# A change to a kernel

A Trainium2 kernel in Tile. Each change is traced through the code before it is run; then its result is given, and at the end why.

## The inputs

From the reference program:

~~~python
kernel_name = 'mk_recurrent_d2_jaxref_r8_99eb28'
~~~

The reference program's inputs, by name, type and shape:

~~~text
L0_attn_x: float32 [1, 2048, 128]
L0_attn_w_qkv: float32 [128, 384]
L0_attn_w_out: float32 [128, 128]
L0_attn_b_out: float32 [128]
L0_attn_gamma: float32 [128]
L0_attn_beta: float32 [128]
L0_ffn_attention_mask: float32 [4, 1, 512, 512]
L0_ffn_position_ids: int32 [4, 512]
L0_ffn_router_w: float32 [128, 1]
L0_ffn_router_b: float32 [1]
L0_ffn_wq: float32 [128, 128]
L0_ffn_wk: float32 [128, 128]
L0_ffn_wv: float32 [128, 128]
L0_ffn_wo: float32 [128, 128]
L0_ffn_w1: float32 [128, 512]
L0_ffn_w2: float32 [512, 128]
L0_ffn_ln1: float32 [128]
L0_ffn_ln2: float32 [128]
L1_attn_W_Q: float32 [16, 128, 64]
L1_attn_W_K: float32 [16, 128, 64]
L1_attn_W_V: float32 [16, 128, 64]
L1_attn_W_O: float32 [16, 64, 128]
L1_attn_b_Q: float32 [16, 64]
L1_attn_b_K: float32 [16, 64]
L1_attn_b_V: float32 [16, 64]
L1_attn_b_O: float32 [128]
L1_ffn_w_gate: int32 [384, 128]
L1_ffn_w_up: int32 [384, 128]
L1_ffn_w_down: int32 [128, 384]
~~~

## The kernel

This version passes the check below. Parts that the changes do not touch are left out, as marked.

~~~python
import math
from contextlib import ExitStack
from fractions import Fraction
import concourse.bass as bass
import concourse.tile as tile
from concourse import mybir
from concourse._compat import with_exitstack
from concourse.masks import make_identity
F32 = mybir.dt.float32
F32R = mybir.dt.float32r
BF16 = mybir.dt.bfloat16
I32 = mybir.dt.int32
U32 = mybir.dt.uint32
AF = mybir.ActivationFunctionType
ALU = mybir.AluOpType
AX = mybir.AxisListType
PSUM = bass.MemoryType.PSUM
DRAM = bass.MemoryType.DRAM
P = 128
S = 2048
D = 128
NC = S // P
NQ = S // 512
H = 16
HD0 = 8
G = 4
KSEL = 256
KC = KSEL - 1
SM = 512
NP = 8
NHB = 3
NS = 6
NEG = -1.0e30
MAGIC = 1.5 * 2.0**23
TWO_PI = 2 * Fraction(
    31415926535897932384626433832795028841971693993751, 10**49
)
def _parts(value, bits, n):
    out = []
    for _ in range(n):
        lsb = Fraction(2) ** (math.frexp(float(value))[1] - bits)
        part = round(value / lsb) * lsb
        out.append(float(part))
        value -= part
    return out
# ... lines 46 to 51 left out
):
    nc = tc.nc
    ctx.enter_context(nc.allow_non_contiguous_dma(reason="small weights and rows of sums"))
    const = ctx.enter_context(tc.tile_pool(name="const", bufs=1))
    small = ctx.enter_context(tc.tile_pool(name="small", bufs=4))
    ident = const.tile([P, P], F32, name="ident")
    make_identity(nc, ident)
    ident_b = const.tile([P, P], BF16, name="ident_b")
    nc.vector.tensor_copy(ident_b, ident)
    def row_load(name, n):
        t = const.tile([P, n], F32, name=f"row_{name}")
        nc.sync.dma_start(out=t, in_=a[name].partition_broadcast(P))
        return t
    def rsqrt(dst, v, n):
        y = small.tile([P, n], F32, tag="rs_y")
        t = small.tile([P, n], F32, tag="rs_t")
        nc.scalar.activation(y, v, AF.Sqrt)
        nc.vector.reciprocal(y, y)
        nc.vector.tensor_tensor(t, y, y, ALU.mult)
        nc.vector.tensor_tensor(t, t, v, ALU.mult)
        nc.vector.tensor_scalar(t, t, -0.5, 1.5, ALU.mult, ALU.add)
        nc.vector.tensor_tensor(dst, y, t, ALU.mult)
    def layernorm(src, dst, n):
        st = small.tile([P, n, 6], F32, tag="ln_st")
        mv = small.tile([P, n, 2], F32, tag="ln_mv")
# ... lines 77 to 79 left out
        v = small.tile([P, n], F32, tag="ln_v")
        r = small.tile([P, n], F32, tag="ln_r")
# ... lines 82 to 87 left out
    xin = const.tile([P, NC, D], F32, name="xin")
    xn1T = const.tile([P, S], F32, name="xn1T")
# ... lines 90 to 94 left out
def transposed(nc, psum, ident, src, dst, tag):
    t = psum.tile([P, 4, P], F32, tag=tag, bufs=NS)
    for i, s in enumerate(src):
        nc.tensor.transpose(t[:, i, :], s, ident)
    n = len(src)
    nc.vector.tensor_copy(dst, t[:, :n, :].rearrange("p a b -> p (a b)"))
@with_exitstack
def layer0(ctx, tc, a, const, small, ident, xin, xn1T, row_load, rsqrt, layernorm):
    nc = tc.nc
    keep = ctx.enter_context(tc.tile_pool(name="l0", bufs=1))
    ps = ctx.enter_context(tc.tile_pool(name="l0_ps", bufs=2, space=PSUM))
    w_qkv = keep.tile([P, 4, G, 3, HD0], F32, name="w_qkv")
# ... lines 107 to 109 left out
    w_k = keep.tile([P, G, 4, 4, HD0], F32, name="w_k")
    w_q = keep.tile([P, G, 4, 4, HD0], F32, name="w_q")
    for i in range(4):
        for t, dst in ((1, w_k), (0, w_q)):
# ... lines 114 to 116 left out
    prow = keep.tile([P, 1], I32, name="prow")
    nc.gpsimd.iota(prow, pattern=[[0, 1]], base=0, channel_multiplier=1)
    lows = []
    for n, bit in (("k", 16), ("q", 8)):
        b = small.tile([P, 1], I32, tag="low_bit")
        nc.vector.tensor_scalar(b, prow, bit, None, ALU.bitwise_and)
        f = keep.tile([P, 1], F32, name=f"low_{n}")
# ... lines 124 to 126 left out
    w_v = keep.tile([P, H, HD0], F32, name="w_v")
    nc.gpsimd.tensor_copy(w_v, w_qkv[:, :, :, 2, :].rearrange("p a b d -> p (a b) d"))
    wo_pad = keep.tile([P, G, D], F32, name="wo_pad")
# ... lines 130 to 136 left out
    router_w = keep.tile([P, 1], F32, name="router_w")
    nc.scalar.dma_start(out=router_w, in_=a["router_w"])
    router_b = row_load("router_b", 1)
    spread = keep.tile([4, P], F32, name="spread")
    nc.gpsimd.memset(spread, 1.0)
    for lo, step in ((0, 1), (31, -1)):
# ... lines 143 to 146 left out
    xne = keep.tile([P, NC, 132], F32, name="xne")
    xnT = keep.tile([P, S], F32, name="xnT")
# ... lines 149 to 154 left out
    g0 = keep.tile([P, NC, D], F32, name="g0")
    rb = ctx.enter_context(tc.tile_pool(name="rb", bufs=1))
    rw = ctx.enter_context(tc.tile_pool(name="rw", bufs=2))
    dram = ctx.enter_context(tc.tile_pool(name="rb_dram", bufs=1, space=DRAM))
    at = ctx.enter_context(tc.tile_pool(name="at", bufs=1))
    aw = ctx.enter_context(tc.tile_pool(name="aw", bufs=2))
# ... lines 161 to 169 left out
):
    nc = tc.nc
    scale = 1.0 / math.sqrt(HD0)
    KB = (P, KC - P)
    def bank(shape):
        return ps.tile(shape, F32, tag="s", bufs=NS, name="t")
    wqkv = rb.tile([P, 3, D], F32, name="r_wqkv")
    for t, n in enumerate(("wq", "wk", "wv")):
        nc.sync.dma_start(out=wqkv[:, t, :], in_=a[n])
    wo = rb.tile([P, D], F32, name="r_wo")
    nc.sync.dma_start(out=wo, in_=a["wo"])
    w1 = rb.tile([P, 512], F32, name="r_w1")
    nc.sync.dma_start(out=w1, in_=a["w1"])
    w2 = rb.tile([P, 4, D], F32, name="r_w2")
# ... lines 184 to 186 left out
    pos = rb.tile([P, NC], I32, name="r_pos")
    nc.sync.dma_start(out=pos, in_=a["pos"])
    tok = rb.tile([P, 512], F32, name="tok")
# ... lines 190 to 193 left out
    before = rb.tile([P, P], F32, name="before")
# ... lines 195 to 199 left out
    last = rb.tile([P, P], F32, name="last")
# ... lines 201 to 210 left out
    rwb = rb.tile([P, P], F32, name="rwb")
    nc.vector.tensor_copy(rwb, router_w.to_broadcast([P, P]))
    wrow = rb.tile([P, S], F32, tag="wrow_qkT", name="wrow")
# ... lines 214 to 219 left out
    wcol = rb.tile([P, NC], F32, name="wcol")
    for i in range(NQ):
        own = rw.tile([P, 4, P], F32, tag="own")
# ... lines 223 to 231 left out
    junk = rb.tile([P, S], BF16, tag="junk_mrows", name="junk")
    cnt = rb.tile([P, 3, NC], F32, name="cnt")
# ... lines 234 to 236 left out
        lo = c * P
# ... lines 238 to 252 left out
    rank = rb.tile([P, NC], F32, name="rank")
    nc.vector.tensor_reduce(rank, cnt.rearrange("p a c -> p c a"), AX.X, ALU.add)
    xs = rb.tile([P, 2, 131], F32, name="xs")
    xs_ps = ps.tile([P, 2, 131], F32, tag="acc1", bufs=1, name="xs_ps")
    nc.vector.memset(xs_ps, 0.0)
    for c in range(NC):
        hot = rw.tile([P, KSEL], F32, tag="hot", bufs=2)
# ... lines 260 to 269 left out
    thr = small.tile([P, 1], F32, tag="thr")
# ... lines 271 to 273 left out
    unsel = rb.tile([P, NC], F32, name="unsel")
    nc.vector.tensor_scalar(unsel, wcol, thr, None, ALU.is_le)
    clamped = small.tile([P, 2], F32, tag="clamped")
    nc.vector.tensor_scalar(clamped, xs[:, :, 129], float(SM - 1), None, ALU.min)
    idx = rb.tile([P, 2], U32, name="idx")
    nc.vector.tensor_copy(idx, clamped)
    mcols = rb.tile([P, 2, SM], F32, tag="mcols_f1", name="mcols")
# ... lines 281 to 285 left out
    mrows = rb.tile([P, 4, KSEL], F32, tag="junk_mrows", name="mrows")
# ... lines 287 to 291 left out
    mdram = dram.tile([SM, KSEL], F32, name="mdram")
    nc.sync.dma_start(out=mdram.rearrange("(i p) k -> p i k", p=P), in_=mrows)
    msel = rb.tile([P, 2, KSEL], F32, name="msel")
# ... lines 295 to 300 left out
    inv = rb.tile([P, 4], F32, name="inv")
    for i in range(4):
        nc.gpsimd.memset(inv[:, i : i + 1], 10000.0 ** (-i / 4.0))
    ang = rb.tile([P, 2, 4], F32, name="ang")
# ... lines 305 to 311 left out
    C = _parts(big, 7, 6)
    T = _parts(TWO_PI, 12, 3)
    def turns(dst, src, period):
        nc.vector.tensor_scalar(dst, src, 1.0 / float(period), MAGIC, ALU.mult, ALU.add)
        nc.vector.tensor_scalar(dst, dst, MAGIC, None, ALU.subtract)
    def take(dst, k, part):
        nc.vector.scalar_tensor_tensor(dst, k, -part, dst, ALU.mult, ALU.add)
    k1 = rb.tile([P, 8], F32, name="k1")
    k2 = rb.tile([P, 2, 8], F32, name="k2")
    two = rb.tile([P, 2, 8], F32, name="two")
# ... lines 322 to 341 left out
    sincos = rb.tile([P, 2, 2, 4], F32, name="sincos")
    nc.scalar.activation(sincos.rearrange("p t b i -> p t (b i)"), two, AF.Sin)
    def rmsnorm(src, gain, dst):
        sq = rw.tile([P, 2, D], F32, tag="sq", bufs=1)
        ss = small.tile([P, 2], F32, tag="ss")
# ... lines 347 to 350 left out
        v = small.tile([P, 2], F32, tag="rms_v")
        rr = small.tile([P, 2], F32, tag="rms_r")
# ... lines 353 to 359 left out
    hn = rb.tile([P, 2, D], F32, tag="hn", name="hn")
    rmsnorm(xs, ln1, hn)
    hnT = rb.tile([P, KSEL], F32, tag="turned", name="hnT")
    transposed(nc, ps, ident, [hn[:, 0, :], hn[:, 1, :]], hnT, "s")
    yield
    v = rb.tile([P, 2, D], F32, name="r_v")
    qkT = rb.tile([P, 2, G, KSEL], F32, tag="wrow_qkT", name="qkT")
    for b in range(2):
# ... lines 368 to 372 left out
        qkv = rw.tile([P, 3 * D], F32, tag="qkv", bufs=1)
        nc.scalar.copy(qkv, t)
        nc.gpsimd.tensor_copy(v[:, b, :], qkv[:, 2 * D :])
        qk = rw.tile([P, 2 * H, 32], F32, tag="qk", bufs=1)
        nc.gpsimd.memset(qk, 0.0)
        heads = qkv[:, : 2 * D].rearrange("p (h d) -> p h d", d=HD0)
        lo, hi = heads[:, :, 0:4], heads[:, :, 4:8]
        sin = sincos[:, 0, b, :].unsqueeze(1).to_broadcast([P, 2 * H, 4])
        cos = sincos[:, 1, b, :].unsqueeze(1).to_broadcast([P, 2 * H, 4])
        u = rw.tile([P, 2 * H, 4], F32, tag="rope")
# ... lines 383 to 385 left out
        u = rw.tile([P, 2 * H, 4], F32, tag="rope")
# ... lines 387 to 389 left out
        for s in range(2):
            t = bank([P, G, P])
            for g in range(G):
                h0 = s * H + 4 * g
                nc.tensor.transpose(
                    t[:, g, :], qk[:, h0 : h0 + 4, :].rearrange("p h d -> p (h d)"), ident
                )
            nc.scalar.copy(qkT[:, s, :, b * P : (b + 1) * P], t)
        yield
    total = rb.tile([P, 2, H], F32, name="total")
    rtot = rb.tile([P, 2, H], F32, name="rtot")
    o = rb.tile([P, 2, D], F32, name="r_o")
    pr, prT = {}, {}
    def head_scores(h):
        g, j = h // 4, h % 4
        rows = slice(32 * j, 32 * j + HD0)
        t = bank([P, 2, KSEL])
        for b in range(2):
            nc.tensor.matmul(
                t[:, b, :], qkT[rows, 0, g, b * P : (b + 1) * P], qkT[rows, 1, g, :],
                start=True, stop=True,
            )
        sc = rw.tile([P, 2, KC], F32, tag="sc")
        nc.vector.scalar_tensor_tensor(
            sc, t[:, :, :KC], scale, msel[:, :, :KC], ALU.mult, ALU.add
        )
        top = small.tile([P, 2], F32, tag="top")
        nc.vector.tensor_reduce(top, sc, AX.X, ALU.max, negate=True)
        p = pr[h] = rw.tile([P, 2, KSEL], F32, tag="pr", name="pr")
        nc.gpsimd.memset(p[:, :, KC:], 0.0)
# ... lines 420 to 424 left out
    def head_turned(h):
        t = bank([P, 2, 2, P])
        for b in range(2):
            for kb in range(2):
                nc.tensor.transpose(t[:, b, kb, :], pr[h][:, b, kb * P : (kb + 1) * P], ident)
        prT[h] = rw.tile([P, 2, 2, P], F32, tag="prT", bufs=3, name="prT")
        nc.vector.tensor_copy(prT[h], t)
    def heads_weighed(hs):
        lo, n = hs[0], len(hs)
        t = bank([P, 2, n, HD0])
        for h in hs:
            for b in range(2):
                for kb in range(2):
                    m = KB[kb]
                    nc.tensor.matmul(
                        t[:, b, h - lo, :],
                        prT[h][:m, b, kb, :],
                        v[:m, kb, h * HD0 : (h + 1) * HD0],
                        start=(kb == 0),
                        stop=(kb == 1),
                    )
        nc.vector.reciprocal(rtot[:, :, lo : lo + n], total[:, :, lo : lo + n])
        nc.vector.tensor_tensor(
            o[:, :, lo * HD0 : (lo + n) * HD0].rearrange("p b (h d) -> p b h d", d=HD0),
            t,
            rtot[:, :, lo : lo + n].unsqueeze(3).to_broadcast([P, 2, n, HD0]),
            ALU.mult,
        )
    for h in range(H + 3):
        if h >= 4 and h % 2 == 0:
            heads_weighed([h - 4, h - 3])
        if 2 <= h < H + 2:
# ... lines 457 to 460 left out
    oT = rb.tile([P, KSEL], F32, tag="turned", name="oT")
    transposed(nc, ps, ident, [o[:, 0, :], o[:, 1, :]], oT, "s")
    yield
    t = bank([P, 2, D])
    for b in range(2):
        nc.tensor.matmul(t[:, b, :], oT[:, b * P : (b + 1) * P], wo, start=True, stop=True)
    y = rb.tile([P, 2, D], F32, name="r_y")
    nc.vector.tensor_tensor(y, t, xs[:, :, 0:D], ALU.add)
    yield
    hn2 = rb.tile([P, 2, D], F32, tag="hn", name="hn2")
    rmsnorm(y, ln2, hn2)
    hn2T = rb.tile([P, KSEL], F32, tag="turned", name="hn2T")
    transposed(nc, ps, ident, [hn2[:, 0, :], hn2[:, 1, :]], hn2T, "s")
    yield
    f1 = rb.tile([P, 4, KSEL], F32, tag="mcols_f1", name="f1")
    for i in range(2):
        t = bank([P, 2, KSEL])
        for f in range(2):
            fb = 2 * i + f
            nc.tensor.matmul(
                t[:, f, :], w1[:, fb * P : (fb + 1) * P], hn2T, start=True, stop=True
            )
        nc.scalar.activation(f1[:, 2 * i : 2 * i + 2, :], t, AF.Gelu_apprx_tanh)
    yield
    t = bank([P, 2, D])
    for b in range(2):
        for fb in range(4):
# ... lines 488 to 490 left out
            )
    nc.vector.tensor_tensor(y, y, t, ALU.add)
    proc = rb.tile([P, 2, D], F32, name="proc")
    for b in range(2):
        nc.vector.tensor_scalar(proc[:, b, :], y[:, b, :], xs[:, b, 128:129], None, ALU.mult)
    yield
    at = small.tile([P, 2, NQ], F32, tag="at")
    for i in range(NQ):
        nc.vector.tensor_scalar(at[:, :, i], xs[:, :, 129], 512.0 * i, None, ALU.subtract)
    for i in range(NQ):
        place = [rw.tile([P, 512], F32, tag="own", name=f"place{b}") for b in range(2)]
        for b in range(2):
            nc.vector.tensor_scalar(place[b], tok, at[:, b, i : i + 1], None, ALU.is_equal)
        t = bank([P, 4, D])
        for c4 in range(4):
            for b in range(2):
                n = KB[b]
                nc.tensor.matmul(
                    t[:, c4, :], place[b][:n, c4 * P : (c4 + 1) * P], proc[:n, b, :],
                    start=(b == 0), stop=(b == 1),
                )
        for c4 in range(4):
            c = 4 * i + c4
            nc.vector.scalar_tensor_tensor(
                g0[:, c, :], xne[:, c, 0:D], unsel[:, c : c + 1], t[:, c4, :],
                ALU.mult, ALU.add,
            )
        gi = g0[:, 4 * i : 4 * i + 4, :]
        nc.scalar.activation(gi, gi, AF.Silu)
        yield
def relu_attention(
    tc, at, aw, small, ps, ident, weights, lows, wo_pad, spread, b_out, gamma, beta,
    xin, xne, xnT, g0, xn1T, layernorm, routed,
):
# ... lines 525 to 528 left out
    def split(dst, t, low):
        high = aw.tile([P, 512], F32R, tag="high")
        nc.scalar.copy(high, t)
        nc.vector.scalar_tensor_tensor(dst, high, low, t, ALU.mult, ALU.add)
    def bank(shape):
        return ps.tile(shape, F32, tag="s", bufs=NS, name="t")
    kT = at.tile([P, G, S], F32R, name="kT")
    va = at.tile([P, NC, H, HD0 + 1], F32, name="va")
    nc.gpsimd.memset(va[:, :, :, HD0 : HD0 + 1], 1.0)
    next(routed)
    for i in range(NQ):
        for g in range(G):
            t = bank([P, 512])
            nc.tensor.matmul(
                t, w_k[:, g, :, :, :].rearrange("p a b d -> p (a b d)"),
                xnT[:, 512 * i : 512 * i + 512], start=True, stop=True,
            )
            split(kT[:, g, 512 * i : 512 * i + 512], t, low_k)
    wv = w_v.rearrange("p h d -> p (h d)")
    for i in range(NQ):
        t = bank([P, 4, P])
        for n in range(4):
            c = 4 * i + n
            nc.tensor.matmul(t[:, n, :], xnT[:, c * P : (c + 1) * P], wv, start=True, stop=True)
        nc.scalar.copy(
            va[:, 4 * i : 4 * i + 4, :, 0:HD0], t.rearrange("p c (h d) -> p c h d", d=HD0)
        )
    last = [None]
    def in_turn(ins):
        if last[0] is not None:
            tc.add_manual_dep(
                ins.ins, last[0].name,
                mybir.DependencyInfo(mybir.DependencyClass.NoSync, mybir.DependencyReason.DATA),
                reason="the order of the steps",
            )
        last[0] = ins.ins
    acc = [ps.tile([P, 512], F32, tag="acc0", bufs=1, name="acc0"), None]
    nc.vector.memset(acc[0], 0.0)
    qTs, on = {}, {}
    def queries(qc):
        for g in range(G):
            t = bank([P, 512])
            w = w_q[:, g, :, :, :].rearrange("p a b d -> p (a b d)")
            nc.tensor.matmul(t, w, xnT[:, 512 * qc : 512 * qc + 512], start=True, stop=True)
            qTs[qc, g] = aw.tile([P, 512], F32R, tag="qT", bufs=5, name=f"qT_{qc}_{g}")
            split(qTs[qc, g], t, low_q)
    def scores(n, busy):
        qc, g, kb = n // 64, n // 16 % 4, n % 16
        r = []
        for j in range(4):
            rows = slice(32 * j, 32 * j + 32)
            t = bank([P, 512])
            in_turn(nc.tensor.matmul(
                t, kT[rows, g, kb * P : (kb + 1) * P], qTs[qc, g][rows, :],
                start=True, stop=True,
            ))
            rt = aw.tile([P, 512], F32, tag="relu", bufs=8, name="rt")
            if (9 * (4 * n + j) % 16 < 9) if busy == 0 else (j + 1) % 4 >= busy - 1:
                nc.scalar.activation(rt, t, AF.Relu, scale=scale)
            else:
                nc.vector.tensor_scalar(rt, t, scale, 0.0, ALU.mult, ALU.max)
            r.append(rt)
        return r
    def products(n, r):
        g, kb = n // 16 % 4, n % 16
        for j in range(4):
            in_turn(nc.tensor.matmul(
                acc[g % 2][32 * j : 32 * j + HD0 + 1, :],
                va[:, kb, 4 * j + g, :],
                r[j],
                start=(kb == 0),
                stop=(kb == NC - 1),
            ))
    def sums_of(qc, g):
        if g == 0:
            on[qc] = aw.tile([P, G, 512], F32, tag="on", bufs=1, name=f"on_{qc}")
        nc.scalar.copy(on[qc][:, g, :], acc[g % 2])
        sums = small.tile([P, 16], F32, tag="sums")
        for j in range(4):
            nc.sync.dma_start(
                out=sums[32 * j : 32 * j + 32, :],
                in_=on[qc][32 * j + HD0 : 32 * j + HD0 + 1, g, :],
            )
        nc.vector.tensor_scalar(sums, sums, 1e-6, None, ALU.add)
        nc.vector.reciprocal(sums, sums)
        rinv = aw.tile([4, 512], F32, tag="rinv", bufs=1, name="rinv")
        nc.sync.dma_start(out=rinv, in_=sums)
        return rinv
    def divided(qc, g, rinv):
        t = bank([P, 512])
        nc.tensor.matmul(t, spread, rinv, start=True, stop=True)
        nc.vector.tensor_tensor(on[qc][:, g, :], on[qc][:, g, :], t, ALU.mult)
    def gated(qc):
        t = bank([P, 4, D])
        for c4 in range(4):
            for g in range(G):
                nc.tensor.matmul(
                    t[:, c4, :], on[qc][:, g, c4 * P : (c4 + 1) * P], wo_pad[:, g, :],
                    start=(g == 0), stop=(g == G - 1),
                )
        cs = slice(4 * qc, 4 * qc + 4)
        y = aw.tile([P, 4, D], F32, tag="y", bufs=1)
        nc.vector.tensor_tensor(y, t, xne[:, cs, 0:D], ALU.add)
        nc.vector.tensor_tensor(y, y, b_out.unsqueeze(1).to_broadcast([P, 4, D]), ALU.add)
        yl = [y[:, c, :] for c in range(4)]
        layernorm(yl, yl, 4)
        nc.vector.tensor_tensor(y, y, gamma.unsqueeze(1).to_broadcast([P, 4, D]), ALU.mult)
        nc.vector.tensor_tensor(y, y, beta.unsqueeze(1).to_broadcast([P, 4, D]), ALU.add)
        nc.vector.tensor_tensor(y, y, g0[:, cs, :], ALU.mult)
        nc.vector.tensor_tensor(xin[:, cs, :], y, xin[:, cs, :], ALU.add)
        layernorm([xin[:, 4 * qc + c, :] for c in range(4)], yl, 4)
        transposed(nc, ps, ident, yl, xn1T[:, 512 * qc : 512 * qc + 512], "s")
    n_steps = NQ * G * NC
    todo = {}
    def plan(n, f, *args):
        todo.setdefault(min(n, n_steps + 1), []).append((f, args))
    queries(0)
    for qc in range(1, NQ):
        plan(64 * qc - 12, queries, qc)
    going = True
    held = None
    for n in range(n_steps + 1):
        if going:
            going = next(routed, "end") != "end"
        if n == 13:
            acc[1] = ps.tile([P, 512], F32, tag="acc1", bufs=1, name="acc1")
            nc.vector.memset(acc[1], 0.0)
        r = scores(n, 0 if not going else 1 if n < 13 else 2) if n < n_steps else None
        if held is not None:
            products(*held)
            m = held[0]
            if m % 16 == 15:
                qc, g = m // 64, m // 16 % 4
                rinv = sums_of(qc, g)
                plan(m + 6, divided, qc, g, rinv)
                if g == G - 1:
                    plan(m + 8, gated, qc)
        held = (n, r)
        for f, args in todo.pop(n, []):
            f(*args)
    for f, args in todo.pop(n_steps + 1, []):
        f(*args)
@with_exitstack
def layer1(ctx, tc, a, const, small, ident, ident_b, x1, xn1T, row_load, out):
    nc = tc.nc
    lw = ctx.enter_context(tc.tile_pool(name="l1", bufs=1))
    ps = ctx.enter_context(tc.tile_pool(name="l1_ps", bufs=2, space=PSUM))
    HID = NHB * P
    W = {}
    for n in ("W_Q", "W_K", "W_V"):
        W[n] = lw.tile([P, NP * P], F32, name=f"w_{n}")
        nc.sync.dma_start(out=W[n], in_=a[n])
    nc.vector.tensor_scalar(W["W_Q"], W["W_Q"], 0.125, None, ALU.mult)
    W_O = lw.tile([P, NP, D], F32, name="w_W_O")
    nc.sync.dma_start(out=W_O, in_=a["W_O"].rearrange("n p m -> p n m"))
    b_q = lw.tile([P, NP], F32, name="b_q")
    nc.sync.dma_start(out=b_q, in_=a["b_Q"])
    nc.vector.tensor_scalar(b_q, b_q, 0.125, None, ALU.mult)
    b_k = lw.tile([P, NP], F32, name="b_k")
    nc.sync.dma_start(out=b_k, in_=a["b_K"])
    b_v = row_load("b_V", NP * P)
    b_o = row_load("b_O", D)
    g1 = lw.tile([P, NC, D], F32, name="g1")
    acc = lw.tile([P, NC, D], F32, name="acc")
    mask_q = lw.tile([P, P], F32, name="mask_q")
# ... lines 694 to 699 left out
    fw = tc.tile_pool(name="l1_f", bufs=1)
    f_pool = fw.__enter__()
    for n, shape in (("w_gate", [P, HID]), ("w_up", [P, HID]), ("w_down", [P, NHB, D])):
        wi = f_pool.tile(shape, I32, tag="wi")
        src = a[n] if n != "w_down" else a[n].rearrange("(b p) m -> p b m", p=P)
        nc.sync.dma_start(out=wi, in_=src)
        ffn[n] = f_pool.tile(shape, F32, name=f"f_{n}")
        nc.vector.tensor_scalar(ffn[n], wi, 1.0 / 127.0, None, ALU.mult)
    for i in range(NQ):
        cols = slice(512 * i, 512 * i + 512)
        hT = f_pool.tile([P, NHB, 512], F32, tag="hT")
        for hb in range(NHB):
            hs = slice(hb * P, (hb + 1) * P)
            t = ps.tile([P, 2, 512], F32, tag="s")
            nc.tensor.matmul(t[:, 0, :], ffn["w_gate"][:, hs], xn1T[:, cols], start=True, stop=True)
            nc.tensor.matmul(t[:, 1, :], ffn["w_up"][:, hs], xn1T[:, cols], start=True, stop=True)
            nc.scalar.activation(hT[:, hb, :], t[:, 0, :], AF.Silu)
            nc.vector.tensor_tensor(hT[:, hb, :], hT[:, hb, :], t[:, 1, :], ALU.mult)
        t = ps.tile([P, 4, D], F32, tag="m", bufs=1)
        for c4 in range(4):
            for hb in range(NHB):
                nc.tensor.matmul(
                    t[:, c4, :], hT[:, hb, c4 * P : (c4 + 1) * P], ffn["w_down"][:, hb, :],
                    start=(hb == 0), stop=(hb == NHB - 1),
                )
        nc.scalar.activation(g1[:, 4 * i : 4 * i + 4, :], t, AF.Silu)
    fw.__exit__(None, None, None)
    wk = ctx.enter_context(tc.tile_pool(name="l1_w", bufs=2))
    K, V, Q, M, Z, ZS, WIDE = {}, {}, {}, {}, {}, {}, {}
    z = ps.tile([P, 2, 2, P], F32, tag="z", bufs=1, name="z")
    def half(e):
        return slice(64 * e, 64 * e + 64)
    def bank():
        return ps.tile([P, 4, P], F32, tag="m", bufs=1, name="m")
    def keys(pr, i):
        ws = slice(pr * P, (pr + 1) * P)
        h, lo = i // 2, 512 * (i % 2)
        if lo == 0:
            for e in range(2):
                K[pr, h, e] = wk.tile([P, 1024], F32R, tag="k", bufs=6, name=f"k_{pr}_{h}_{e}")
        t = bank().rearrange("p a b -> p (a b)")
        nc.tensor.matmul(
            t, W["W_K"][:, ws], xn1T[:, 512 * i : 512 * i + 512], start=True, stop=True
        )
        parts = []
        for e in range(2):
            k = K[pr, h, e][:, lo : lo + 512]
            parts.append((k[half(1 - e), :], t[half(e), :], b_k[half(e), pr : pr + 1], k[half(e), :]))
        return split(parts)
    def split(parts):
        for low, t, b, high in parts:
            nc.scalar.activation(high, t, AF.Identity, bias=b)
        def later():
            for low, t, b, high in parts:
                nc.vector.scalar_tensor_tensor(low, t, b, high, ALU.add, ALU.subtract)
        return later
    def values(pr, i):
        ws = slice(pr * P, (pr + 1) * P)
        h, lo = i // 2, 4 * (i % 2)
        if lo == 0:
            V[pr, h] = wk.tile([P, 8, P], F32, tag="v", bufs=3, name=f"v_{pr}_{h}")
        t = bank()
        for c4 in range(4):
            c = 4 * i + c4
            nc.tensor.matmul(
                t[:, c4, :], xn1T[:, c * P : (c + 1) * P], W["W_V"][:, ws], start=True, stop=True
            )
        def later():
            nc.vector.tensor_tensor(
                V[pr, h][:, lo : lo + 4, :], t,
                b_v[:, ws].unsqueeze(1).to_broadcast([P, 4, P]), ALU.add,
            )
        return later
    def queries(pr, qc):
        ws = slice(pr * P, (pr + 1) * P)
        t = bank().rearrange("p a b -> p (a b)")
        nc.tensor.matmul(
            t, W["W_Q"][:, ws], xn1T[:, 512 * qc : 512 * qc + 512], start=True, stop=True
        )
        parts = []
        for e in range(2):
            q = Q[pr, qc, e] = wk.tile([P, 2, 512], F32R, tag="q", bufs=6, name=f"q_{pr}_{qc}_{e}")
            parts.append((q[half(e), 1, :], t[half(e), :], b_q[half(e), pr : pr + 1], q[half(e), 0, :]))
        low = split(parts)
        def later():
            low()
            for e in range(2):
                q = Q[pr, qc, e]
                nc.sync.dma_start(
                    out=q[half(1 - e), :, :].bitcast(F32), in_=q[half(e), :, :].bitcast(F32)
                )
        return later
    def scores(pr, c, h, e):
        qc, c4 = c // 4, c % 4
        q, k = Q[pr, qc, e], K[pr, h, e]
        n = min(1024, (c + 1) * P - 1024 * h)
        if (pr, qc) not in M:
            M[pr, qc] = wk.tile([P, 2, 4, 2], F32, tag="tops", bufs=3, name=f"tops_{pr}_{qc}")
            Z[pr, qc] = wk.tile([P, 2, 4, 2], F32, tag="sums", bufs=3, name=f"sums_{pr}_{qc}")
        t = ps.tile([P, 1024], F32, tag="s", name="t")
        top = M[pr, qc][:, h, c4, e : e + 1]
        def step(lo, part):
            hi = min(lo + 512, n)
            nc.tensor.matmul(
                t[:, lo:hi], q[:, part, c4 * P : (c4 + 1) * P], k[:, lo:hi],
                start=(part == 0), stop=(part == 1),
            )
        def maximum():
            if h == c // 8:
                nc.vector.tensor_tensor(t[:, n - P : n], t[:, n - P : n], mask_q, ALU.add)
            nc.vector.tensor_reduce(top, t[:, :n], AX.X, ALU.max, negate=True)
        steps = [(step, (lo, part)) for lo in range(0, n, 512) for part in range(2)]
        return steps, maximum, (t, n, top)
    def exponentials(pr, c, h, e, t, n, top):
        p = wk.tile([P, 1024], F32, tag="p", bufs=4, name="p")
        nc.scalar.activation(
            p[:, :n], t[:, :n], AF.Exp, bias=top,
            accum_out=Z[pr, c // 4][:, h, c % 4, e : e + 1],
        )
        return [p[:, lo : lo + P] for lo in range(0, n, P)]
    def turned(pt, ci, ex, kbs, copy):
        n = len(kbs)
        t = ps.tile([P, 4, P], F32, tag="t", name="t")
        def step(i):
            nc.tensor.transpose(t[:, i, :], ex[kbs[i]], ident)
        def evicted():
            copy(pt[:, kbs[0] : kbs[0] + n, ci, :], t[:, :n, :])
        return [(step, (i,)) for i in range(n)], evicted
    def weigh(pr, c0, h, slot, pts):
        n0 = min(8, c0 + 1 - 8 * h)
        n1 = min(8, c0 + 2 - 8 * h)
        def step(kb):
            lo = 0 if kb < n0 else 1
            for e in range(2):
                nc.tensor.matmul(
                    z[half(e), slot, lo:2, :], V[pr, h][:, kb, half(e)], pts[e][:, kb, lo:2, :],
                    start=(kb == 0), stop=(kb >= n0 - 1), skip_group_check=(kb >= n0),
                )
        return [(step, (kb,)) for kb in range(n1)]
    def halves(qc):
        return 1 + qc // 2
    def ratios(pr, qc):
        m = M[pr, qc].rearrange("p h c e -> p h (c e)")
        least = small.tile([P, 1, 8], F32, tag="least", name="least")
        nc.vector.tensor_tensor(least, m[:, 0:1, :], m[:, 1:2, :], ALU.min)
        nc.vector.tensor_tensor(m, least.to_broadcast([P, 2, 8]), m, ALU.subtract)
        nc.scalar.activation(m, m, AF.Exp)
    def shares(pr, qc):
        n = halves(qc)
        m = M[pr, qc].rearrange("p h c e -> p h (c e)")
        s = Z[pr, qc].rearrange("p h c e -> p h (c e)")
        if n == 2:
            nc.vector.tensor_tensor(s, s, m, ALU.mult)
            nc.vector.tensor_tensor(s[:, 0, :], s[:, 0, :], s[:, 1, :], ALU.add)
        nc.vector.reciprocal(s[:, 0, :], s[:, 0, :])
        if n == 2:
            nc.vector.tensor_tensor(m, s[:, 0:1, :].to_broadcast([P, 2, 8]), m, ALU.mult)
            s = m
        for h in range(n):
            w = WIDE[pr, qc, h] = wk.tile([P, 8, 64], F32, tag="wide", name="wide")
            nc.gpsimd.tensor_copy(w, s[:, h, :].unsqueeze(2).to_broadcast([P, 8, 64]))
    def divided(pr, qc, h):
        t = bank()
        w = WIDE[pr, qc, h].rearrange("p (c e) d -> p c (e d)", e=2)
        for c4 in range(4):
            nc.tensor.transpose(t[:, c4, :], w[:, c4, :], ident)
        def later():
            nc.vector.tensor_tensor(ZS[pr, qc, h], ZS[pr, qc, h], t, ALU.mult)
        return later
    def output(pr, qc):
        n = halves(qc)
        t = bank()
        for c4 in range(4):
            for h in range(n):
                nc.tensor.matmul(
                    t[:, c4, :], ZS[pr, qc, h][:, c4, :], W_O[:, pr, :],
                    start=(h == 0), stop=(h == n - 1),
                )
        def later():
            cs = slice(4 * qc, 4 * qc + 4)
            base = b_o.unsqueeze(1).to_broadcast([P, 4, D]) if pr == 0 else acc[:, cs, :]
            nc.vector.tensor_tensor(acc[:, cs, :], t, base, ALU.add)
            if pr == NP - 1:
                res = wk.tile([P, 4, D], F32, tag="res", bufs=1, name="res")
                nc.vector.tensor_tensor(res, acc[:, cs, :], g1[:, cs, :], ALU.mult)
                nc.vector.tensor_tensor(res, res, x1[:, cs, :], ALU.add)
                nc.sync.dma_start(out=out.rearrange("(c p) d -> p c d", p=P)[:, cs, :], in_=res)
        return later
    def four(c0, h):
        return [(c0 + ci, h, e) for e in range(2) for ci in range(2)]
    order = []
    for many, few in (((4, 0), (0, 0)), ((6, 0), (2, 0)), ((8, 0), (8, 1)), ((10, 0), (10, 1))):
        for x in zip(four(*many), four(*few)):
            order += x
    for c0, h in ((12, 0), (14, 0), (12, 1), (14, 1)):
        order += four(c0, h)
    per = len(order)
    rows = [(pr, *x) for pr in range(NP) for x in order]
    ahead = []
    for pr in range(NP):
        first = pr * per
        for row, f, i in (
            (-14, keys, 0), (-11, keys, 1), (-8, values, 0), (-6, values, 1),
            (-10, queries, 0), (-4, queries, 1), (2, keys, 2), (4, keys, 3),
            (6, queries, 2), (8, values, 2), (10, values, 3), (22, queries, 3),
        ):
            ahead.append((first + row, f, (pr, i)))
    ahead.sort(key=lambda x: x[0])
    while ahead[0][0] < 0:
        _, f, args = ahead.pop(0)
        f(*args)()
    pts, slots, left, todo, made = {}, {}, {}, [], {}
    for r, (pr, c, h, e) in enumerate(rows):
        left[pr, c // 2, h] = left.get((pr, c // 2, h), 0) + 1
        left[pr, c // 4] = left.get((pr, c // 4), 0) + 1
    ends = sorted({max(r for r, x in enumerate(rows) if (x[0], x[1] // 2, x[2]) == key)
                   for key in left if len(key) == 3})
    n_slots, after, later = 0, [], None
    def run(steps):
        for f, args in steps:
            f(*args)
    def mixed(a, b):
        return a + b
    r = 0
    with tc.manual_schedule(
        engines={mybir.EngineType.PE, mybir.EngineType.Activation, mybir.EngineType.DVE}
    ):
        while r < len(rows) + 2 or todo or after or later:
            row = rows[r] if r < len(rows) else None
            old = rows[r - 2] if 2 <= r < len(rows) + 2 else None
            s_steps, t_steps, t2_steps = [], [], []
            if row:
                s_steps, maximum, made[r] = scores(*row)
            if old:
                pr, c, h, e = old
                key, ci = (pr, c // 2, h), c % 2
                nb = min(8, c + 1 - 8 * h)
                small_row = min(8, c // 2 * 2 + 2 - 8 * h) <= 4
                if (*key, e) not in pts:
                    pts[(*key, e)] = wk.tile(
                        [P, 4 if small_row else 8, 2, P], F32,
                        tag="pt4" if small_row else "pt8", bufs=4, name="pt",
                    )
                pt = pts[(*key, e)]
                ex = made.pop(r - 2)
                on_act = nb > 4 or r % 4 < 2
                t_steps, evicted = turned(
                    pt, ci, ex, list(range(min(nb, 4))),
                    nc.scalar.copy if on_act else nc.vector.tensor_copy,
                )
            v_steps = []
            if todo:
                share = -(-len(todo) // max(1, due + 1 - r))
                v_steps, todo = todo[:share], todo[share:]
            run(mixed(s_steps, t_steps))
            if row:
                maximum()
            if later:
                later()
                later = None
            if old:
                evicted()
            if row:
                made[r] = exponentials(*row, *made[r])
            if old and nb > 4:
                t2_steps, evicted = turned(pt, ci, ex, list(range(4, nb)), nc.vector.tensor_copy)
            run(mixed(v_steps, t2_steps))
            if t2_steps:
                evicted()
            if old:
                left[key] -= 1
                if not left[key]:
                    due = min((x + 2 for x in ends if x > r), default=r + 4)
                    slot = n_slots % 2
                    n_slots += 1
                    todo += weigh(pr, c // 2 * 2, h, slot, (pts[(*key, 0)], pts[(*key, 1)]))
                    def kept(pr=pr, c0=c // 2 * 2, h=h, slot=slot, r=r):
                        qc = c0 // 4
                        if (pr, qc, h) not in ZS:
                            ZS[pr, qc, h] = wk.tile([P, 4, P], F32, tag="zs", bufs=5, name="zs")
                        lo = c0 % 4
                        nc.scalar.copy(ZS[pr, qc, h][:, lo : lo + 2, :], z[:, slot, :, :])
                        left[pr, qc] -= 4
                        if not left[pr, qc]:
                            if halves(qc) == 2:
                                after.append((ratios, (pr, qc)))
                            after.append((shares, (pr, qc)))
                            for i in range(halves(qc)):
                                after.append((divided, (pr, qc, i)))
                            after.append((output, (pr, qc)))
                    todo.append((kept, ()))
            if after:
                f, args = after.pop(0)
                later = f(*args)
            elif ahead and ahead[0][0] <= r:
                _, f, args = ahead.pop(0)
                later = f(*args)
            r += 1
def kernel(**inputs):
    import numpy as np
    import concourse.bacc as bacc
    from concourse.bass_utils import run_bass_kernel_spmd
    v = {n: np.asarray(x) for n, x in inputs.items()}
    at_most = np.minimum(np.arange(S), SM - 1)
    given = {
        "x": v["L0_attn_x"][0],
        "w_qkv": v["L0_attn_w_qkv"],
        "w_out": v["L0_attn_w_out"],
        "b_out": v["L0_attn_b_out"],
        "gamma": v["L0_attn_gamma"],
        "beta": v["L0_attn_beta"],
        "maskT": v["L0_ffn_attention_mask"][0, 0].T,
        "pos": v["L0_ffn_position_ids"][0][at_most].reshape(NC, P).T,
        "router_w": v["L0_ffn_router_w"],
        "router_b": v["L0_ffn_router_b"],
        "wq": v["L0_ffn_wq"],
        "wk": v["L0_ffn_wk"],
        "wv": v["L0_ffn_wv"],
        "wo": v["L0_ffn_wo"],
        "w1": v["L0_ffn_w1"],
        "w2": v["L0_ffn_w2"],
        "ln1": v["L0_ffn_ln1"],
        "ln2": v["L0_ffn_ln2"],
        "W_Q": v["L1_attn_W_Q"].transpose(1, 0, 2).reshape(D, -1),
        "W_K": v["L1_attn_W_K"].transpose(1, 0, 2).reshape(D, -1),
        "W_V": v["L1_attn_W_V"].transpose(1, 0, 2).reshape(D, -1),
        "W_O": v["L1_attn_W_O"].reshape(NP, P, D),
        "b_Q": v["L1_attn_b_Q"].reshape(NP, P).T,
        "b_K": v["L1_attn_b_K"].reshape(NP, P).T,
        "b_V": v["L1_attn_b_V"].reshape(-1),
        "b_O": v["L1_attn_b_O"],
        "w_gate": v["L1_ffn_w_gate"].T,
        "w_up": v["L1_ffn_w_up"].T,
        "w_down": v["L1_ffn_w_down"].T,
    }
    nc = bacc.Bacc("TRN2", target_bir_lowering=False, num_devices=1)
    arrays, aps = {}, {}
    for name, x in given.items():
        x = np.ascontiguousarray(x)
        arrays[f"in_{name}"] = x
        aps[name] = nc.dram_tensor(
            f"in_{name}", x.shape, mybir.dt.from_np(x.dtype), kind="ExternalInput"
        ).ap()
    out = nc.dram_tensor("out_0", (S, D), F32, kind="ExternalOutput").ap()
    with tile.TileContext(nc) as tc:
        mixed_layers_kernel(tc, aps, out)
    r = run_bass_kernel_spmd(nc, [arrays], core_ids=[0])
    return r.results[0]["out_0"].reshape(1, S, D)
~~~

## The check

Each version is built for the chip and then run in the instruction-level simulator with its race detector on. The run must end, and the outputs must be finite and agree with the reference within bounds. A version can fail by a data race, a semaphore race, a deadlock, NaN or inf, wrong values, a read of memory that it has not written, or a refusal by the build. The simulator fills memory that was never written with NaN and refuses most reads of bytes that still belong to an earlier tile. Tile gives a tile its slot at its first write; tiles of one tag take their slots in the order in which the code first writes them, while other ready work may be reordered; a deadlock over slots is found when the kernel is built.

## Change 1, to the kernel above

~~~diff
--- before.py
+++ after.py
@@ -794,8 +794,8 @@
         q, k = Q[pr, qc, e], K[pr, h, e]
         n = min(1024, (c + 1) * P - 1024 * h)
         if (pr, qc) not in M:
-            M[pr, qc] = wk.tile([P, 2, 4, 2], F32, tag="tops", bufs=3, name=f"tops_{pr}_{qc}")
-            Z[pr, qc] = wk.tile([P, 2, 4, 2], F32, tag="sums", bufs=3, name=f"sums_{pr}_{qc}")
+            M[pr, qc] = wk.tile([P, 2, 4, 2], F32, tag="tops", bufs=6, name=f"tops_{pr}_{qc}")
+            Z[pr, qc] = wk.tile([P, 2, 4, 2], F32, tag="sums", bufs=6, name=f"sums_{pr}_{qc}")
         t = ps.tile([P, 1024], F32, tag="s", name="t")
         top = M[pr, qc][:, h, c4, e : e + 1]
         def step(lo, part):
@@ -865,16 +865,15 @@
             nc.tensor.transpose(t[:, c4, :], w[:, c4, :], ident)
         def later():
             nc.vector.tensor_tensor(ZS[pr, qc, h], ZS[pr, qc, h], t, ALU.mult)
+            if h:
+                nc.vector.tensor_tensor(ZS[pr, qc, 0], ZS[pr, qc, 0], ZS[pr, qc, 1], ALU.add)
         return later
     def output(pr, qc):
-        n = halves(qc)
         t = bank()
         for c4 in range(4):
-            for h in range(n):
-                nc.tensor.matmul(
-                    t[:, c4, :], ZS[pr, qc, h][:, c4, :], W_O[:, pr, :],
-                    start=(h == 0), stop=(h == n - 1),
-                )
+            nc.tensor.matmul(
+                t[:, c4, :], ZS[pr, qc, 0][:, c4, :], W_O[:, pr, :], start=True, stop=True
+            )
         def later():
             cs = slice(4 * qc, 4 * qc + 4)
             base = b_o.unsqueeze(1).to_broadcast([P, 4, D]) if pr == 0 else acc[:, cs, :]
@@ -893,107 +892,117 @@
             order += x
     for c0, h in ((12, 0), (14, 0), (12, 1), (14, 1)):
         order += four(c0, h)
-    per = len(order)
-    rows = [(pr, *x) for pr in range(NP) for x in order]
+    per = len(order) // 2
+    turns = [
+        [(pr, *order[i]), (pr, *order[i + 1])] for pr in range(NP) for i in range(0, 2 * per, 2)
+    ]
     ahead = []
     for pr in range(NP):
-        first = pr * per
-        for row, f, i in (
-            (-14, keys, 0), (-11, keys, 1), (-8, values, 0), (-6, values, 1),
-            (-10, queries, 0), (-4, queries, 1), (2, keys, 2), (4, keys, 3),
-            (6, queries, 2), (8, values, 2), (10, values, 3), (22, queries, 3),
+        for turn, f, i in (
+            (-9, queries, 0), (-8, keys, 0), (-7, keys, 1), (-6, queries, 1), (-4, values, 0),
+            (-2, values, 1), (0, keys, 2), (1, keys, 3), (2, queries, 2), (4, values, 2),
+            (6, values, 3), (9, queries, 3),
         ):
-            ahead.append((first + row, f, (pr, i)))
+            ahead.append((pr * per + turn, f, (pr, i)))
     ahead.sort(key=lambda x: x[0])
     while ahead[0][0] < 0:
         _, f, args = ahead.pop(0)
         f(*args)()
-    pts, slots, left, todo, made = {}, {}, {}, [], {}
-    for r, (pr, c, h, e) in enumerate(rows):
-        left[pr, c // 2, h] = left.get((pr, c // 2, h), 0) + 1
-        left[pr, c // 4] = left.get((pr, c // 4), 0) + 1
-    ends = sorted({max(r for r, x in enumerate(rows) if (x[0], x[1] // 2, x[2]) == key)
-                   for key in left if len(key) == 3})
-    n_slots, after, later = 0, [], None
-    def run(steps):
-        for f, args in steps:
-            f(*args)
-    def mixed(a, b):
-        return a + b
-    r = 0
+    left, last = {}, {}
+    for r, rows in enumerate(turns):
+        for pr, c, h, e in rows:
+            for key in ((pr, c // 2, h), (pr, c // 4)):
+                left[key] = left.get(key, 0) + 1
+                last[key] = r
+    ends = sorted({r for key, r in last.items() if len(key) == 3})
+    pts, ex, todo, done, after, later = {}, {}, [], [], [], []
+    n_slots, due, r, waited = 0, 0, 0, 0
+    def blocks(pr, c, h, e):
+        key = (pr, c // 2, h)
+        nb = min(8, c + 1 - 8 * h)
+        few = min(8, c // 2 * 2 + 2 - 8 * h) <= 4
+        if (*key, e) not in pts:
+            pts[(*key, e)] = wk.tile(
+                [P, 4 if few else 8, 2, P], F32, tag="pt4" if few else "pt8", bufs=4, name="pt"
+            )
+        x = ex.pop((pr, c, h, e))
+        return [(pts[(*key, e)], c % 2, x, lo, min(4, nb - lo)) for lo in range(0, nb, 4)]
+    def turned(items, i0):
+        out = []
+        for i, (pt, ci, x, lo, n) in enumerate(items):
+            t = ps.tile([P, 4, P], F32, tag="t", name="t")
+            for k in range(n):
+                nc.tensor.transpose(t[:, k, :], x[lo + k], ident)
+            copy = (nc.scalar.copy, nc.vector.tensor_copy)[(i + i0) % 2]
+            out.append((copy, pt[:, lo : lo + n, ci, :], t[:, :n, :]))
+        return out
+    def evicted(items):
+        for copy, dst, t in items:
+            copy(dst, t)
+    def kept(pr, c0, h, slot):
+        qc = c0 // 4
+        if (pr, qc, h) not in ZS:
+            ZS[pr, qc, h] = wk.tile([P, 4, P], F32, tag="zs", bufs=5, name="zs")
+        nc.scalar.copy(ZS[pr, qc, h][:, c0 % 4 : c0 % 4 + 2, :], z[:, slot, :, :])
+        left[pr, qc] -= 4
+        if not left[pr, qc]:
+            if halves(qc) == 2:
+                after.append((ratios, (pr, qc)))
+            after.append((shares, (pr, qc)))
+            for i in range(halves(qc)):
+                after.append((divided, (pr, qc, i)))
+            after.append((output, (pr, qc)))
     with tc.manual_schedule(
         engines={mybir.EngineType.PE, mybir.EngineType.Activation, mybir.EngineType.DVE}
     ):
-        while r < len(rows) + 2 or todo or after or later:
-            row = rows[r] if r < len(rows) else None
-            old = rows[r - 2] if 2 <= r < len(rows) + 2 else None
-            s_steps, t_steps, t2_steps = [], [], []
-            if row:
-                s_steps, maximum, made[r] = scores(*row)
-            if old:
-                pr, c, h, e = old
-                key, ci = (pr, c // 2, h), c % 2
-                nb = min(8, c + 1 - 8 * h)
-                small_row = min(8, c // 2 * 2 + 2 - 8 * h) <= 4
-                if (*key, e) not in pts:
-                    pts[(*key, e)] = wk.tile(
-                        [P, 4 if small_row else 8, 2, P], F32,
-                        tag="pt4" if small_row else "pt8", bufs=4, name="pt",
-                    )
-                pt = pts[(*key, e)]
-                ex = made.pop(r - 2)
-                on_act = nb > 4 or r % 4 < 2
-                t_steps, evicted = turned(
-                    pt, ci, ex, list(range(min(nb, 4))),
-                    nc.scalar.copy if on_act else nc.vector.tensor_copy,
-                )
-            v_steps = []
+        while r < len(turns) + 1 or todo or done or after or later:
+            rows = turns[r] if r < len(turns) else []
+            old = turns[r - 1] if 1 <= r < len(turns) + 1 else []
+            while done:
+                kept(*done.pop(0))
+            new = []
+            for row in rows:
+                steps, maximum, what = scores(*row)
+                for f, args in steps:
+                    f(*args)
+                maximum()
+                new.append((row, what))
+            for f in later:
+                f()
+            later = []
+            banks = [x for row in old for x in blocks(*row)]
+            cut = (len(banks) + 1) // 2
+            evicted(turned(banks[:cut], 0))
+            for row, what in new:
+                ex[row] = exponentials(*row, *what)
             if todo:
                 share = -(-len(todo) // max(1, due + 1 - r))
-                v_steps, todo = todo[:share], todo[share:]
-            run(mixed(s_steps, t_steps))
-            if row:
-                maximum()
-            if later:
-                later()
-                later = None
-            if old:
-                evicted()
-            if row:
-                made[r] = exponentials(*row, *made[r])
-            if old and nb > 4:
-                t2_steps, evicted = turned(pt, ci, ex, list(range(4, nb)), nc.vector.tensor_copy)
-            run(mixed(v_steps, t2_steps))
-            if t2_steps:
-                evicted()
-            if old:
+                for f, args in todo[:share]:
+                    f(*args)
+                todo = todo[share:]
+            evicted(turned(banks[cut:], cut))
+            for pr, c, h, e in old:
+                key = (pr, c // 2, h)
                 left[key] -= 1
                 if not left[key]:
-                    due = min((x + 2 for x in ends if x > r), default=r + 4)
+                    due = min((x + 1 for x in ends if x > r), default=r + 2)
                     slot = n_slots % 2
                     n_slots += 1
                     todo += weigh(pr, c // 2 * 2, h, slot, (pts[(*key, 0)], pts[(*key, 1)]))
-                    def kept(pr=pr, c0=c // 2 * 2, h=h, slot=slot, r=r):
-                        qc = c0 // 4
-                        if (pr, qc, h) not in ZS:
-                            ZS[pr, qc, h] = wk.tile([P, 4, P], F32, tag="zs", bufs=5, name="zs")
-                        lo = c0 % 4
-                        nc.scalar.copy(ZS[pr, qc, h][:, lo : lo + 2, :], z[:, slot, :, :])
-                        left[pr, qc] -= 4
-                        if not left[pr, qc]:
-                            if halves(qc) == 2:
-                                after.append((ratios, (pr, qc)))
-                            after.append((shares, (pr, qc)))
-                            for i in range(halves(qc)):
-                                after.append((divided, (pr, qc, i)))
-                            after.append((output, (pr, qc)))
-                    todo.append((kept, ()))
-            if after:
+                    todo.append((lambda *x: done.append(x), (pr, c // 2 * 2, h, slot)))
+            f = None
+            if after and after[0][0] in (ratios, shares):
+                g, args = after.pop(0)
+                g(*args)
+            if ahead and ahead[0][0] <= r:
+                _, f, args = ahead.pop(0)
+            elif after and after[0][0] in (divided, output) and waited < r:
                 f, args = after.pop(0)
-                later = f(*args)
-            elif ahead and ahead[0][0] <= r:
-                _, f, args = ahead.pop(0)
-                later = f(*args)
+            if not after or after[0][0] in (ratios, shares):
+                waited = r + 1
+            if f:
+                f = f(*args)
+                later = [f] if f else []
             r += 1
 def kernel(**inputs):
     import numpy as np
~~~

### Trace

1. Hunks in diff order.
 - `tops` and `sums` go from bufs=3 to bufs=6.
 - `divided.later` adds `ZS[pr, qc, 0] += ZS[pr, qc, 1]` on VectorE when h is 1.
 - `output` drops the h loop: one matmul per c4 from `ZS[pr, qc, 0]`, start=stop=True, into tag "m".
 - `per` is halved; `turns` holds row pairs; the `ahead` offsets are new.
 - `left`, `last`, `ends` are rebuilt per turn; `turned`, `evicted`, `blocks`, `kept` are redefined; a `done` list is added.
 - The loop handles two rows per turn, transposes them one turn later, and gates `divided`/`output` by `waited`. Tags touched besides `tops` and `sums`: s, t, m, z, p, pt4, pt8, zs, wide, k, q, v.

2. Turn table. `order` has 32+16=48 entries, so per=24. Turns 0-3 pair c0=4 with c0=0; 4-7 pair 6 with 2; 8-11 pair (8,0) with (8,1); 12-15 pair (10,0) with (10,1). Then 16-17 are (12,0), 18-19 (14,0), 20-21 (12,1), 22-23 (14,1). The ends are 3, 7, 11, 15, 17, 19, 21, 23. Each three-part key counts 4 rows. `left[pr, qc]` counts 8, 8, 16, 16, and `kept` subtracts 4 per key: 2, 2, 4, 4 calls. The counts match.

3. Are the operands ready when the scores read them? The `ahead` turns modulo 24 are 15, 16, 17, 18, 20, 22, 0, 1, 2, 4, 6, 9, all distinct, and `ahead` is served first, so none slips. Q0, K0, Q1 are issued at -9..-6 and their `later` runs a turn afterwards, before turn 0. K for h=1 comes at 0 and 1, Q2 at 2; first use is turn 8. Q3 at 9, first use 16. V0 is complete at -1 and weighed from turn 5; V1 is complete at 7 and weighed from 13. For pr=0 the prologue runs `f(*args)()`. All are written before being read.

4. Slots of k, q, v. k has 6: K[pr+1,1] at turn 24 takes the slots of K[pr,0], last read at 19. q has 6, three chunks: Q3 at 9 takes Q0 (last 7); Q0' at 15 takes Q1 (7); Q1' at 18 takes Q2 (15); Q2' at 26 takes Q3 (23). v has 3: V[pr+1,1] at 28 takes V[pr,0], last weighed by turn 22; V[pr+2,0] at 44 takes V[pr,1], weighed by 28. Every reuse points backward in program order.

5. PSUM tags. s 2x2 banks, t 2, m 1, z 1: eight. Can `turned` ask for three t tiles before any eviction? It emits all its transposes first. Two rows with nb up to 8 give at most 4 blocks; `cut = (len(banks) + 1) // 2` gives 2+2 (or 2+1, 1+1). Two at most, which fits bufs=2. For s, two tiles are written per turn and both are released by that turn's `exponentials`, before the next turn's matmuls. For m, one f per turn, and its `later` runs in the next turn before the next f.

6. p tiles, bufs=4. Turn r writes two while the second half of the transposes still reads one of turn r-1's two; turn r-2's were last read in turn r-1. At most four are live, so there is no cycle. `ex` is popped in `blocks` before the new keys are stored, and the keys are the same row tuples.

7. Does `todo` drain before new groups come? A group ending at turn 3 is pushed at r=4 with due=8; at r=8 `max(1, due + 1 - r)` is 1, so all remaining entries run before the push. The others: pushed 8 due 12, 12 due 16, 16 due 18, 18 due 20, 20 due 22, 22 due 24, 24 due 28; the last at 192 is due 194. It drains each time.

8. z. Its two slots share one 2 KiB bank. The Trainium skill's PSUM page says a starting matmul clears the written bits of the whole bank in its quadrants. Could that hit an open group? `todo` runs weigh A entirely, then B, so A is closed before B's kb=0; the cleared bits leave A's data intact. The two e halves use different quadrants. Could group C overwrite slot 0 before `kept` reads A? A, B and C are never in `todo` together (step 7), and `while done: kept(...)` opens the next turn before any C step. At pushes of one group, slots still alternate with `kept` between them. It holds.

9. pt8, bufs=4 (two keys). (8,0) first written at r=9, (4,0) weighed by 8; (10,0) at 13, (6,0) by 12; (12,0) at 17, (8,0) by 16; (14,0) at 19, (10,0) by 18; (12,1) at 21, (12,0) by 20; (14,1) at 23, (14,0) by 22; next (4,0) at 25, (12,1) by 24; next (6,0) at 29, (14,1) by 28. pt4: (8,1) at 9, (0,0) by 8; (10,1) at 13, (2,0) by 12; next (0,0) at 25 long after. Block extents: c=11, h=1 gives nb=4 in a 4-block tile. `kb < n0` covers both ci, and kb>=n0 only ci=1, so each block read has been written.

10. The `after` queue and zs, bufs=5. First pair: qc1 completes at 12: shares 12, divided 13, output 14. qc0 completes at 13: shares 15, divided 19, output 21. qc2 completes at 19: ratios 22, shares 23, divided 27 and 29, output 31. qc3 completes at 29: ratios 32, shares 33, divided 34 and 35, output 36. Second pair: qc1' completes at 36: shares 37, divided 38, output 43; qc0': 44, 45, 47; qc2': 48, 49, 51, 53, 55; qc3': 56 to 60, after which turn 60 looks like turn 36, so it is periodic.
 zs creations in the second pair: 32, 33, 40, 41, 45, 49, then 56, 57. Releases: 43, 47, 55, 54, 60, 60. At 41 four are live (qc3's ended at 36); at 45 four; at 49 four; at 56 three. At 25 in the first pair, the sixth tile finds qc1's slot free since 14. ScalarE never waits on a later PE instruction.

11. tops and sums. In `turns[0]` qc1 precedes qc0 for both creation and first write. At turn 48, qc1' was shared at 37 and qc0' at 44; qc2' and qc3' stay live, the new two make four of six. For qc0/qc1 the h=1 part is unwritten, but `halves` is 1, so `ratios` is not queued and `shares` reads index 0. wide, bufs=2: the next `shares` reaches the queue head only after the previous `output` was popped, so all earlier wide tiles have had their transposes issued.

12. Is the new sum right? Divided h=0 precedes h=1; each `later` multiplies its own half, then h=1 adds. Output pops at least one turn after divided h=1, and `later` runs ahead of it. Both halves are SBUF fp32 tiles on all partitions, legal for VectorE. W_O is linear, so sum then product equals the former accumulation. For qc<2 no h=1 is touched.

13. End of loop and `waited`. After `shares` at turn r, waited equals r, so `divided` is held one turn and then proceeds; no permanent block. The `while` condition includes `done` and `later`, so trailing outputs finish. With old empty, cut=0 and nothing is made. `f` is reset to None before use; every f returns a `later`. acc for pr precedes pr+1 in FIFO order.

14. Space. The growth is six 64-byte tiles, 384 bytes. Layer 1 printed pools come to about 196 KiB against about 208, so no tight sum. Part of layer1 and mixed_layers_kernel is left out and not guessed.

15. Weighing. No fault was followed to an end. The riskiest access is the ScalarE read of a z slot after the next group may have begun in the same bank; it is closed by `while done: kept(*done.pop(0))` at the turn's start with the drain by `due`. The forecast is that the version will pass.

Verdict before the run: it passes the check (chance of passing: 89 in 100).

### Result

The version passed the check. It also gave the right result on a Trainium2 chip.

## Why change 1 passed

A near version deadlocked:

~~~text
DeadlockException: Deadlock detected!
Tile sums_1_2_8652 (needed by I-8678, InstActivation from kernel.py::815) is waiting for a slot of tag 'sums' of pool 'l1_w' (bufs=3); all of that tag's slots are held by sums_0_3_7832, sums_1_0_8301, sums_1_1_8292.
Tile t_8695 (needed by I-8696, InstMatmult from kernel.py::803) is waiting for a slot of tag 's' of pool 'l1_ps' (bufs=2); all of that tag's slots are held by t_8653, t_8659.
If the tiles on a line above must be live at the same time, raise bufs= for their tag or give some of them another tag.
  line 1053, in kernel: with tile.TileContext(nc) as tc:
~~~

From that version to this one:

~~~diff
--- before.py
+++ after.py
@@ -795,6 +795,6 @@
         n = min(1024, (c + 1) * P - 1024 * h)
         if (pr, qc) not in M:
-            M[pr, qc] = wk.tile([P, 2, 4, 2], F32, tag="tops", bufs=3, name=f"tops_{pr}_{qc}")
-            Z[pr, qc] = wk.tile([P, 2, 4, 2], F32, tag="sums", bufs=3, name=f"sums_{pr}_{qc}")
+            M[pr, qc] = wk.tile([P, 2, 4, 2], F32, tag="tops", bufs=6, name=f"tops_{pr}_{qc}")
+            Z[pr, qc] = wk.tile([P, 2, 4, 2], F32, tag="sums", bufs=6, name=f"sums_{pr}_{qc}")
         t = ps.tile([P, 1024], F32, tag="s", name="t")
         top = M[pr, qc][:, h, c4, e : e + 1]
~~~

With `bufs=3` the tightest place is the `sums` tag. At turn 32, `exponentials` first writes `sums_1_2` through `accum_out`. Three tiles are still live then:
- `sums_0_3`: its `shares` is only popped at turn 33.
- `sums_1_1`: shared at 37.
- `sums_1_0`: shared at 44.

These are exactly the holders that the near version's message lists, under `bufs=3`. Under `tc.manual_schedule` the Activation for `sums_1_2` precedes the `shares` code that would free a slot. The message's second line follows: `t_8653` and `t_8659`, likely turn 32's two score tiles, are released only by those blocked exponentials, so `t_8695` gets no slot of tag `s`.

Four tiles are live at turns 32, 48 and 56. The hunk that sets `bufs=6` covers that with two spare. `tops` is not named in the message: for qc 0 and 1 `halves` is 1, no `ratios` runs, and `shares` does not read `m`, so those tiles end with their last exponential.

The deciding rule, from the message and the code: a tile needs a slot at its first write, and the ordered engine streams may not place that write before the readers that free it. A smaller count such as 4 or 5 is not run.

The trace in hindsight. Step 11 decided it: it counts live `tops` and `sums` ("make four of six"). It tests turn 48 and omits turn 32, where the near version stopped; the recount there is also four. Step 10's queue times recount correctly (shares at 33, 37, 44, 49, 57). Step 15 names the `z` slot as riskiest, while the near run points to `sums`.

Step 5 is false only in the "1+1" of "(or 2+1, 1+1)": each turn pairs a two-block row with a one- or two-block row, so only 2+1 and 2+2 occur. The limit of two `t` tiles stands.

Step 3 is early in "weighed from 13": the group (8,0) stands first in `todo` with nine entries, turns 13 to 16 each run three of the twelve, and so V for h=1 is first read at turn 16. That only widens the margin.

The result settles the doubts over `z`, `pt8`, `zs` and space. Step 14 notes left-out parts and guesses nothing from them.

To carry over. When a software pipeline under a manual schedule delays the consumer of a per-chunk statistic behind a queue, list each tile's first write and last reader by turn across the seam between two outer iterations, and compare the peak with `bufs` for each tag.
